# A change to a kernel

A Trainium2 kernel in raw Bass. Each change is traced through the code before it is run; then its result is given, and at the end why.

## The inputs

From the reference program:

~~~python
kernel_name = 'mk_xattn_ffn_d1_seqx_r4_2c03c5'
~~~

The reference program's inputs, by name, type and shape:

~~~text
x: float32 [2, 512, 1024]
pos_BxS: int32 [2, 512]
ctx_1024: float32 [2, 1024, 256]
L0_xattn_attn_read_w: float32 [256, 3, 4]
L0_xattn_attn_read_g: float32 [768]
L0_xattn_attn_read_b: float32 [768]
L0_xattn_qkv_w: float32 [3, 256, 256]
L0_xattn_attn_wod_w: float32 [264, 256]
L0_xattn_attn_wab_w: float32 [112, 256]
L0_xattn_attn_wab_b: float32 [112]
L0_xattn_attn_du_w: float32 [256, 8]
L0_xattn_attn_du_b: float32 [256]
L0_xattn_mlp_read_w: float32 [256, 2, 4]
L0_xattn_mlp_read_g: float32 [512]
L0_xattn_mlp_read_b: float32 [512]
L0_xattn_mlp_wod_w: float32 [264, 1024]
L0_xattn_mlp_wab_w: float32 [112, 1024]
L0_xattn_mlp_wab_b: float32 [112]
L0_xattn_mlp_du_w: float32 [256, 8]
L0_xattn_mlp_du_b: float32 [256]
L0_ffn_w1: float32 [3584, 1024]
L0_ffn_mean_w1: float32 [3584, 1024]
L0_ffn_w2: float32 [1024, 3584]
L0_ffn_mean_w2: float32 [1024, 3584]
L0_ffn_w3: float32 [3584, 1024]
L0_ffn_mean_w3: float32 [3584, 1024]
~~~

## The kernel

This version passes the check below. Parts that the changes do not touch are left out, as marked.

~~~python
from contextlib import ExitStack
import numpy as np
import concourse.bass as bass
from concourse import mybir
F32 = mybir.dt.float32
F32R = mybir.dt.float32r
BF16 = mybir.dt.bfloat16
I32 = mybir.dt.int32
ALU = mybir.AluOpType
ACT = mybir.ActivationFunctionType
AX = mybir.AxisListType
P = 128
BATCH, SEQ, HID = 2, 512, 1024
H, C, RH = 256, 4, 16
HS = H // RH
DR, M, NH = 8, 1024, 16
WAYS = (3, 2)
HD = H // NH
HALF = HD // 2
INTER = 3584
TILES = BATCH * SEQ // P
TPB = SEQ // P
HH = H // P
KF = HID // P
MT = M // P
JT = INTER // P
BANK = 512
NA = (C - 1) * RH
NAB = 2 * NA + RH
NZ = H + NAB + DR
EPS = 1e-5
SSM_EPS = 1e-5
MASKED = -1e30
TWO_PI_BITS = 9
LN_EXP = "natural_log_exp_and_others"
def two_pi_parts():
    left, parts = 2 * np.pi, []
    for _ in range(3):
        step = 2.0 ** (np.floor(np.log2(left)) - (TWO_PI_BITS - 1))
        parts.append(float(np.floor(left / step) * step))
        left -= parts[-1]
    return parts + [float(np.float32(left))]
class Steps:
    def __init__(self, eng, sem):
        self.eng, self.sem, self.n = eng, sem, 0
    def __call__(self, ins):
        ins.then_inc(self.sem, 1)
        self.n += 1
        return self.n
    def wait(self):
        self.eng.wait_ge(self.sem, self.n)
UNITS = 3 * JT
PARTS = 3
NB = HID // P
VW = HD + 1
VT = NH * VW + 32 - VW
QUADS = NH // 4
HALVES = 2
HQ = SEQ // HALVES
GROUPS = [(b, half, quad) for b in range(BATCH) for half in range(HALVES) for quad in range(QUADS)]
PIECES = {("S", 0): [(0, 1)], ("S", 1): [(3,), (2,)], ("T", 0): [(0, 1)], ("T", 1): [(0, 1), (2, 3)]}
def units_of(kind, g):
    return [(kind, g, n) for n in range(len(PIECES[kind, GROUPS[g][1]]))] if g < len(GROUPS) else []
SEQ_UNITS = units_of("S", 0)
# ... lines 65 to 69 left out
S_UNIT = [u for u, unit in enumerate(SEQ_UNITS) if unit[0] == "S"]
T_UNIT = [u for u, unit in enumerate(SEQ_UNITS) if unit[0] == "T"]
TURN = {u: n for found in (S_UNIT, T_UNIT) for n, u in enumerate(found)}
UNIT = {unit: u for u, unit in enumerate(SEQ_UNITS)}
def last_unit(kind, g):
    return UNIT[units_of(kind, g)[-1]]
def pieces(u):
    kind, g, n = SEQ_UNITS[u]
    half, at, found = GROUPS[g][1], 0, []
    for tile in PIECES[kind, half][n]:
        first = max(half * HQ, tile * P) - half * HQ
        cols = (tile + 1) * P if kind == "S" else HQ - first
        found.append((tile, at, cols, first))
        at += cols
    return found
RAT = [("PE", 1.48), ("DVE", 0.27), ("PE", 0.27), ("ACT", 0.26), ("PE", 0.59), ("ACT", 1.48), ("DVE", 1.52, 0.2),
       ("ACT", 0.83), ("DVE", 2.68, 0.25), ("POOL", 1.81), ("POOL", 0.72), ("DVE", 1.94, 1.94)]
WORK = {
# ... lines 88 to 108 left out
MEASURER = ("DVE", "DVE", "POOL")
DIFFERENCE = {"DVE": ("DVE", 1.22, 1.22), "POOL": ("POOL", 2.35)}
LATER, SOON = 42, 70
GATING = 2 * JT
ISSUE, LANDING, HOP, TABLE = 0.8, 1.6, 0.05, 1.3
AHEAD_OF = {"PE": 0.16, "DVE": 0.08, "ACT": 0.09, "POOL": 0.04, "SP": 0.0}
LOADED = {("front", 0, 0): 6.0, ("front", 1, 0): 8.0, ("front", 2, 0): 19.0, ("front", 3, 0): 21.0, ("front", 4, 0): 27.0,
          ("front", 5, 0): 29.0, ("diag", 0, 0): 14.0, ("front", 0, 13): 17.0, ("diag", 1, 0): 25.0}
HOLD = {("front", 4): (2, ("front", 5)), ("front", 6): (2, ("front", 10)), ("front", 11): (2, ("front", 12)),
# ... lines 118 to 123 left out
ATTENTION_BANKS = 4
EARLY_BANK = (4, 6, 0)
EARLY = len(EARLY_BANK)
LAST_COEF = 3
TURNED = {("front", 4): ("front", 6), ("back", 12): ("back", 14)}
def measurer(t):
    if t < SOON:
        return MEASURER[t % len(MEASURER)]
    return "DVE" if t - SOON in LATE_HERE.values() else "POOL"
def measured_by(engine, t):
    return sum(measurer(n) == engine for n in range(t + 1))
def engine_and_time(key):
    stage, t, part = key
    found = found_work(stage, t, part)
    slow = SLOW.get(found[0], 1.0)
    return found[0], slow * found[1], slow * (found[2] if len(found) > 2 else found[1] if found[0] == "POOL" else 0.0)
# ... lines 140 to 155 left out
    def after(*key):
        if key[1] >= 0:
            found.append(key)
# ... lines 159 to 161 left out
        after(stage, max([n for n in range(t) if measurer(n) == measurer(t)], default=-1), part)
# ... lines 163 to 289 left out
def lead(key):
    stage, t, part = key
    if stage in ("fill", "use", "weigh"):
        t = SEQ_UNITS[t][1]
    per = {"front": 2, "back": 2, "finish": 2, "row": 2, "norm": 2, "mlp": MT, "coef": 1, "raw": EARLY, "prep": EARLY,
           "early": EARLY, "measure": SOON, "ctx": 1, "diag": 1, "x": TILES}.get(stage, QUADS)
    ahead = AHEAD.get(stage, ())
    return (FIRST[stage][t // per] if stage in FIRST else 0.0) + (ahead[part] if part < len(ahead) else 0.0) + OWN.get(key, 0.0)
def phase_one_order():
# ... lines 299 to 331 left out
    def begin(at, us, way):
        if way:
            for a, b in shared:
                if a - (at + us - way) >= way:
                    break
                at = max(at, b - (us - way))
        return at
    def freed(n):
        return done.get(owner[n][1]) if owner[n] else 0.0
# ... lines 341 to 355 left out
    while ready:
# ... lines 357 to 377 left out
        if got:
            banks[key] = got
            had[key] = sorted({owner[n][0] for n in got if owner[n]})
            if stage == "fill":
                last = ("use", len(SEQ_UNITS) - 1, 0)
            elif stage == "weigh":
                last = ("out", SEQ_UNITS[t][1], 0)
# ... lines 385 to 390 left out
        if (stage, part) in TURNED:
            turned_had[key] = turned and turned[0]
            deps[stage, t, part + 1] += [turned[1]] if turned else []
            turned = (key, (TURNED[stage, part][0], t, TURNED[stage, part][1]))
        if stage in ("back", "finish") and not part:
            n = min((n for n in range(2) if not sets[n] or sets[n] + (11,) in done),
                    key=lambda n: done[sets[n] + (11,)] if sets[n] else 0.0)
# ... lines 398 to 409 left out
        for x in users[key]:
            left[x] -= 1
            if not left[x]:
                ready.add(x)
        order.append((engine,) + key)
    assert len(order) == len(nodes)
    return order, banks, had, turned_had, set_of, set_had, [who[0] for who in owner]
MEASURE_WEIGHT, PULL = 4.47, 0.00092
FIRST = {"back": (-2.4, -2.5, -3, -2.9), "coef": (8.6,), "ctx": (-4.9,), "diag": (28, 24.3), "early": (-22.7,),
         "fill": (6.8, 1.5, -1, 0.1), "finish": (-3.7, -3.8, -3.5, -15), "front": (-6.8, -7.1, -7.2, -8.5),
         "measure": (0.1,), "mlp": (-0.2, -3.2, -4.1, -2.7), "norm": (3.3, 0.5, -1.2, -6.6),
         "out": (-4, -5.1, -0.7, 5.7), "prep": (0.6,), "raw": (1.1,), "row": (-6, 3.2, 8.5, 6.4),
         "turnmax": (2.3, 4.9, 4.6, 0.5), "use": (-1.3, -1.7, -1.4, -2.3), "weigh": (3.1, 1.7, 0.3, -0.7), "x": (13.1,)}
AHEAD = {
         "back": (2.4, 5.4, 8.2, 3.3, 3.1, 9.3, 3.1, 1.9, 2.3, 3.8, 8.3, 2.7, 2.1, 2.8, 0.9, 2.4, 5, 3.1, 3.3, 1.8, 2.3),
         "coef": (-13.8, -20.2, 3.4), "ctx": (-4.7,), "diag": (-24.3,), "early": (6.8, 5.8, 5.8, -2.2), "fill": (0.1,),
         "finish": (1.7, 2.9, 5.8, 4.3, 3, 8.6, 2.5, 4.9, 8.4, 3.8, 0.8, 4, 1.1, 3.9, 1.3, -2.5, 2.5),
         "front": (8.1, 9.3, 8.2, 7.6, 30.4, 9.1, 10, 8.5, 7.5, 17.1, 8.6, 8.1, 7.5, 10.9, 7.5, 8.1, 8),
         "measure": (-1.9, 0.1, 0), "mlp": (-1.3, 5.4, 8.3), "norm": (0.3, -15.6, 2.2, 2.1), "out": (5.1,),
         "prep": (3.9, 0.5, -12.8), "raw": (1.2, 1, -0.5), "row": (8.6, 7.3, 18.3, 13.7), "turnmax": (-0.2, 7),
         "use": (2.1,), "weigh": (-1.1,), "x": (7.3,)}
OWN = {}
SLOW = {"PE": 0.99, "DVE": 1.116, "ACT": 1.024, "POOL": 0.98}
NAMES = ("w1", "w3", "w2")
GROUP = 2
NEED = [(which, g - back + kk) for g in range(0, JT + GROUP, GROUP) for kk, which, back in
        ((0, "w1", 0), (0, "w3", 0), (1, "w1", 0), (1, "w3", 0), (0, "w2", GROUP), (1, "w2", GROUP)) if 0 <= g - back < JT]
PLACE = {need: n for n, need in enumerate(NEED)}
LOADED_AFTER, SUMMED_IN = {5: 3, 6: 3, 7: 3, 8: 3, 9: 2}, {0: 1, 1: 2, 2: 3, 3: 3, 4: 3, 5: 2}
SUMMED, LATE_HERE = 6, {1: 2, 2: 5, 3: 8, 4: 11}
DIFFERED_AFTER = {5: 2, 6: 2, 7: 2, 8: 2, 9: 2}
RAWS, W13, W2 = 3, 3, 3
def bass_layer(nc: bass.Bass, d: dict, out: bass.AP):
    with ExitStack() as whole:
        def sem(name):
            return whole.enter_context(nc.semaphore(name))
        def sems(names):
            return [sem(n) for n in names.split()]
        def sb(stack, name, shape, dt=F32):
            return stack.enter_context(nc.sbuf_tensor(name, shape, dt))
        hid = sb(whole, "hid", [P, TILES, HID])
        ident = sb(whole, "ident", [P, P])
        coeff = sb(whole, "coeff", [P, 3])
        power = sb(whole, "power", [P, 3])
        x2_stat = sb(whole, "x2_stat", [P, TILES, 16])
        absum = sb(whole, "absum", [P, 3, JT])
        csum = sb(whole, "csum", [P, 3])
        ones = sb(whole, "ones", [P, P])
        quad = whole.enter_context(nc.psum_tensor("quad", [P, 4, BANK], F32))
        pairs = [whole.enter_context(nc.psum_tensor(f"pair{n}", [P, 2, BANK], F32)) for n in range(2)]
        banks = [quad[:, n, :] for n in range(4)] + [pairs[n // 2][:, n % 2, :] for n in range(4)]
        two_banks = [quad[:, 0:2, :], quad[:, 2:4, :], pairs[0][:, :, :], pairs[1][:, :, :]]
        attention = whole.enter_context(ExitStack())
        def sba(name, shape, dt=F32):
            return sb(attention, name, shape, dt)
# ... lines 465 to 506 left out
        between = whole.enter_context(ExitStack())
        sb(between, "before_late", [P, 4 * KF * SEQ + 2 * RAWS * HID + 2 * W13 * KF * P + 3 * HID])
        late = sb(between, "late", [P, W2, 2, HID])
        between.close()
        ffn = whole.enter_context(ExitStack())
        def sbf(name, shape, dt=F32):
            return sb(ffn, name, shape, dt)
        xnT = [[sbf(f"xnT_{p}0", [P, KF, SEQ], F32R) for p in ("hi", "lo")]]
        raws = [[sbf(f"raw_{k}{n}", [P, HID]) for k in ("w", "base")] for n in range(RAWS)]
        w13 = [[sbf(f"w13_{p}{n}", [P, KF, P], F32R) for p in ("hi", "lo")] for n in range(W13)]
        works = [sbf("work0", [P, HID])]
# ... lines 518 to 526 left out
        def split(j):
            return last_ht[j % GROUP] if j >= JT - GROUP else tuple(x[:, :] for x in ht[j % GROUP])
        def weight_of(j):
            if j == JT - 1:
                return tuple(x[:, :, :].rearrange("p a b -> p (a b)") for x in w13[(2 * JT - 1) % W13])
            return tuple(x[:, :] for x in w2[j % W2])
        def measured(t):
            if t >= SOON:
                return tuple(late[:, (t - SOON) % W2, k, :] for k in range(2))
            if t % PARTS == 0:
                return part[:, 0, :], part[:, 1, :]
            n = t % PARTS - 1
            if t < LATER:
                return tuple(ctxw[:, n, k, :] for k in range(2))
            if t < SOON:
                return tuple(big[0][:, 4 * n + 2 * k:4 * n + 2 * k + 2, :].rearrange("p a b -> p (a b)") for k in range(2))
        ld_const, ld_win0, ld_wqkv, ld_wr0, ld_wr1, ld_win1, ld_ctx, ld_again = sems(
            "ld_const ld_win0 ld_wqkv ld_wr0 ld_wr1 ld_win1 ld_ctx ld_again")
        ld_x = [sem(f"ld_x{t}") for t in range(TILES)]
        ld_part = [sem(f"ld_part{n}") for n in range(PARTS)]
        ld_late = [sem(f"ld_late{n}") for n in range(W2)]
        ld_raw = [sem(f"ld_raw{n}") for n in range(RAWS)]
        stored = [sem(f"stored{n}") for n in range(3)]
        pe_step, act_step, dve_step, pool_step = sems("pe_step act_step dve_step pool_step")
        consts, angle, sines, rope_ok, masks = sems("consts angle sines rope_ok masks")
        fr_var, fr_pow, fr_nrm, fr_ln, fr_xt, fr_x, fr_ymm = sems("fr_var fr_pow fr_nrm fr_ln fr_xt fr_x fr_ymm")
        fr_var3, fr_pow3, fr_nrm3, fr_yn = sems("fr_var3 fr_pow3 fr_nrm3 fr_yn")
        fr_yt, fr_yT, fr_qkv, fr_qb, fr_wide, fr_qt, fr_q = sems("fr_yt fr_yT fr_qkv fr_qb fr_wide fr_qt fr_q")
        at_s, at_m, at_nm, at_q, at_t, at_p, at_pv, at_ev = sems("at_s at_m at_nm at_q at_t at_p at_pv at_ev")
        rw_t, rw_o, rw_ot, rw_y, eyes, diags = sems("rw_t rw_o rw_ot rw_y eyes diags")
        ro_mm, ro_b, ro_bt, ro_dl, ro_low, ro_sp, ro_z, ro_a, ro_A, ro_q, ro_s, ro_skip, ro_h = (
            sems(f"{k}0 {k}1") for k in
            "ro_mm ro_b ro_bt ro_dl ro_low ro_sp ro_z ro_a ro_A ro_q ro_s ro_skip ro_h".split())
        bk_xt, bk_x, bk_ymm, bk_var, bk_pow, bk_nrm, bk_yn, bk_yt, bk_in = sems(
            "bk_xt bk_x bk_ymm bk_var bk_pow bk_nrm bk_yn bk_yt bk_in")
        ml_mm, ml_s, ml_g = sems("ml_mm ml_s ml_g")
        bk_v, fi_v, fi_q, fi_x, fi_var, fi_pow, fi_ok = sems("bk_v fi_v fi_q fi_x fi_var fi_pow fi_ok")
        me_dve, me_pool, me_abs, c_ones, c_sum, c_mm, c_ok = sems("me_dve me_pool me_abs c_ones c_sum c_mm c_ok")
        n_wk, n_t, n_hi, n_lo = sems("n_wk n_t n_hi n_lo")
        f_diff, f_sign, f_w, f_hi, f_lo = sems("f_diff f_sign f_w f_hi f_lo")
        g_mm, g_silu, g_mul, g_hhi, g_hlo, o_mm, o_acc = sems("g_mm g_silu g_mul g_hhi g_hlo o_mm o_acc")
        order, banks_of, had, turned_had, set_of, set_had, had_last = phase_one_order()
        acts = [key for key in order if key[0] == "ACT" and key[1] != "measure"]
        table_after = {a[2]: b[1] != "mlp" for a, b in zip(acts, acts[1:]) if a[1] == "mlp"}
        def bank_of(*key):
            return banks[banks_of[key][0]]
        def banks2_of(*key):
            return two_banks[banks_of[key][0] // 2]
        def banks_free(eng, *key):
            readers_through(eng, had[key])
        def readers_through(eng, users):
            for stage, t, part in users:
                if stage == "front":
                    eng.wait_ge({4: fr_x, 6: fr_yn, 11: fr_yT, 13: fr_qb, 15: fr_q}[part], t + 1)
                elif stage == "fill":
                    eng.wait_ge(at_m, len(S_UNIT))
                    eng.wait_ge(at_p, len(T_UNIT))
                elif stage == "turnmax":
                    eng.wait_ge(at_q, t + 1)
                elif stage == "weigh":
                    eng.wait_ge(at_ev, SEQ_UNITS[t][1] + 1)
                elif stage == "row":
                    eng.wait_ge(rw_y, t + 1)
                elif stage == "back" and part:
                    eng.wait_ge({12: bk_x, 14: bk_yn, 19: bk_in}[part], t + 1)
                elif stage in ("back", "finish"):
# ... lines 593 to 599 left out
        def turned_free(eng, *key):
            if turned_had[key]:
                stage, t, part = turned_had[key]
                eng.wait_ge({"front": fr_ymm, "back": bk_ymm}[stage], t + 1)
        def set_free(eng, stage, t):
            if set_had[stage, t]:
                stage, t = set_had[stage, t]
                n = ("back", "finish").index(stage)
                eng.wait_ge(ro_h[n], t + 1)
                eng.wait_ge(ro_skip[n], t + 1)
        def gate_bank(u, b):
            return EARLY_BANK[u] + b if u < EARLY else 4 + 2 * ((u - EARLY) % 2) + b
        def gate_turn(u, b):
            return EARLY * b + u + 1 if u < EARLY else 2 * u + b + 1
        def gate_free(eng, u):
            if u >= EARLY:
                before = u - EARLY if u < EARLY + 2 else u - 2
                if before % 2:
                    eng.wait_ge(g_mul, before + 1)
                else:
                    eng.wait_ge(g_silu, before + 2)
        def by_channel(t):
            return hid[:, t, :].rearrange("p (k c j) -> p c k j", c=C, j=32)
        def front_read(t, o):
            return banks2_of("front", t, 6)[:, :, 0:384].rearrange("p hh (k o j) -> p hh k o j", k=4, o=3)[:, :, :, o, :]
        def back_read(t, o):
            return bank_of("back", t, 14).rearrange("p (k o j) -> p k o j", k=NB, o=2)[:, :, o, :]
        def x_at(t):
            if t < 3:
                return probs[t // 2][:, :, :].rearrange("p a b -> p (a b)")[:, t % 2 * HID:(t % 2 + 1) * HID]
            if t == 3:
                return inT[:, :, :].rearrange("p a b -> p (a b)")
            return inner[:, 4 * (t % 2):4 * (t % 2) + 4, :].rearrange("p a b -> p (a b)")
        def rows_of(turned, t):
            return turned[:, :, t % TPB * P:(t % TPB + 1) * P]
        def turned_rows(t):
            return banks2_of("norm", t, 1).rearrange("p a (b c) -> p (a b) c", b=4)
        def again_turn(t):
            return 16 * (t + 1)
        def attention_over(eng):
            eng.wait_ge(at_pv, len(T_UNIT))
            eng.wait_ge(rw_t, TILES)
        def phase_one_over(eng):
            eng.wait_ge(me_abs, SOON)
            eng.wait_ge(c_ok, 1)
            eng.wait_ge(fi_ok, TILES)
            eng.wait_ge(fi_x, TILES)
        block = whole.enter_context(nc.Block())
        @block.sync
        def _(sp):
            def load_raw(n):
                which, j = NEED[n]
                w, base = raws[n % RAWS]
                sp.dma_start(w[:, :], d[which][j]).then_inc(ld_raw[n % RAWS], 16)
                sp.dma_start(base[:, :], d["mean_" + which][j]).then_inc(ld_raw[n % RAWS], 16)
            sp.dma_start(ident[:, :], d["ident"]).then_inc(ld_const, 16)
            sp.dma_start(cmask, d["cmask"]).then_inc(ld_const, 16)
            sp.dma_start(pos_i[:, :], d["pos"]).then_inc(ld_const, 16)
            sp.dma_start(inv[:, :], d["inv_freq"]).then_inc(ld_const, 16)
            sp.dma_start(gb[:, :, :, :], d["gb"]).then_inc(ld_const, 16)
            for t in range(TPB):
                sp.dma_start(x_at(t), d["x"][t]).then_inc(ld_x[t], 16)
                if t == 1:
                    sp.dma_start(w_in[0], d["w_in0"]).then_inc(ld_win0, 16)
                    sp.dma_start(wqkv[:, :, :], d["wqkv"]).then_inc(ld_wqkv, 16)
            sp.dma_start(w_in[1], d["w_in1"]).then_inc(ld_win1, 16)
            for t in (TPB, TPB + 1):
                sp.dma_start(x_at(t), d["x"][t]).then_inc(ld_x[t], 16)
            for n, ld in enumerate((ld_wr0, ld_wr1)):
                sp.dma_start(wcat[n][:, :, :], d[f"wcat{n}"]).then_inc(ld, 16)
                sp.dma_start(bias_ab[n][:, :], d[f"bias_ab{n}"]).then_inc(ld, 16)
                sp.dma_start(dut[n][:, :], d[f"dut{n}"]).then_inc(ld, 16)
            for engine, stage, t, part in order:
                if engine != "SP":
                    continue
                if stage == "measure":
# ... lines 676 to 678 left out
                    if t == LATER:
                        sp.wait_ge(at_pv, TURN[last_unit("T", len(GROUPS) // 2 - 1)] + 1)
                    w, base = measured(t)
                    sp.dma_start(w, d[NAMES[n]][j]).then_inc(ld_part[t % PARTS], 16)
                    sp.dma_start(base, d["mean_" + NAMES[n]][j]).then_inc(ld_part[t % PARTS], 16)
                elif stage == "ctx":
                    sp.wait_ge(me_abs, LATER)
# ... lines 686 to 698 left out
            t = SOON
            for n in range(EARLY, len(NEED)):
                sp.wait_ge(f_lo, n - RAWS + 1)
                load_raw(n)
                for _ in range(LOADED_AFTER.get(n, 0)):
                    if t == SOON:
                        phase_one_over(sp)
                    elif t >= SOON + W2:
                        sp.wait_ge(me_abs, t - W2 + 1)
                    which, j = divmod(t, JT)
                    w, base = measured(t)
                    sp.dma_start(w, d[NAMES[which]][j]).then_inc(ld_late[(t - SOON) % W2], 16)
                    sp.dma_start(base, d["mean_" + NAMES[which]][j]).then_inc(ld_late[(t - SOON) % W2], 16)
                    t += 1
            for t in range(TILES):
                sp.wait_ge(o_acc, (JT // GROUP - 1) * 2 * TILES + 2 * t + 2)
                sp.dma_start(out[t], works[t % 3][:, :]).then_inc(stored[t % 3], 16)
            for n in range(3):
                sp.wait_ge(stored[n], 16 * len(range(n, TILES, 3)))
        @block.tensor
        def _(pe):
            def turn_blocks(source, blocks, target):
                for k in range(blocks):
                    a = pe.transpose(target[:, k // 4, (k % 4) * P:(k % 4 + 1) * P], source(k), ident[:, :])
                return a
            def turn_hid(t, target):
                return turn_blocks(lambda k: hid[:, t, k * P:(k + 1) * P], NB, target)
# ... lines 726 to 773 left out
            def turn_max(g):
                target = bank_of("turnmax", g, 0)
                pe.wait_ge(at_m, TURN[last_unit("S", g)] + 1)
                banks_free(pe, "turnmax", g, 0)
                for i in range(TPB // HALVES):
                    a = pe.transpose(target[:, i * P:(i + 1) * P], negwide[:, i, :], ident[:, :])
                a.then_inc(at_nm, 1)
# ... lines 781 to 849 left out
            def passes(stat, mov):
                return [(stat[0], mov[0]), (stat[1], mov[0]), (stat[0], mov[1])]
            def gate(u, b, ks):
                for k in ks:
                    for n, (ww, xx) in enumerate(passes(w13[u % W13], xnT[b])):
                        a = pe.matmul(banks[gate_bank(u, b)], ww[:, k, :], xx[:, k, :],
                                      start=k == 0 and n == 0, stop=k == KF - 1 and n == 2)
                if k == KF - 1:
                    a.then_inc(g_mm, 1)
            def outputs(g):
                pe.wait_ge(f_lo, PLACE["w2", GROUP * g + GROUP - 1] + 1)
                for t in range(TILES):
                    pe.wait_ge(g_hlo, (GROUP * g + GROUP - 1) * 2 + t // TPB + 1)
# ... lines 863 to 881 left out
            for engine, stage, t, part in order:
# ... lines 883 to 942 left out
                elif stage == "early":
                    if part == 0:
                        pe.wait_ge(f_lo, t + 1)
                        pe.wait_ge(n_lo, TPB)
                        banks_free(pe, "early", t, 0)
                    gate(t, 0, range(2 * part, 2 * part + 2))
            for g in range(JT // GROUP):
# ... lines 950 to 954 left out
                for s in range(EARLY if g == 0 else 0, 4):
                    u = 4 * g + s
                    pe.wait_ge(f_lo, PLACE[("w1", "w3")[u % 2], u // 2] + 1)
                    gate_free(pe, u)
                    for b in range(BATCH):
# ... lines 960 to 968 left out
        def _(act):
            step = Steps(act, act_step)
            def front(t, part):
                b, col = t // TPB, (t % TPB) * P
                if part == 3:
                    st = stats["ln"][t % 2]
                    act.wait_ge(fr_nrm, t + 1)
                    act.activation(by_channel(t), x_at(t).rearrange("p (c k j) -> p c k j", c=C, j=32), ACT.Identity,
                                   bias=st[:, 14:15], scale=st[:, 15:16]).then_inc(fr_ln, 1)
                elif part == 5:
                    act.wait_ge(fr_xt, t + 1)
# ... lines 980 to 1001 left out
                elif part == 16:
                    source = banks2_of("front", t, 15)
                    act.wait_ge(fr_qt, t + 1)
                    for n in range(2):
                        a = act.activation(big[b][:, 4 * n:4 * n + 4, col:col + P],
                                           source[:, n, :].rearrange("p (a b) -> p a b", a=4), ACT.Copy,
                                           scale=(HD ** -0.5, 1.0)[n])
                    a.then_inc(fr_q, 1)
            def exponentials(u):
                cols = sum(piece[2] for piece in pieces(u))
                act.wait_ge(at_t, TURN[u] + 1)
                if TURN[u] >= 2:
                    act.wait_ge(at_pv, TURN[u] - 1)
                act.activation(probs[TURN[u] % 2][:, :, 0:cols], quad[:, :, 0:cols], ACT.Exp).then_inc(at_p, 1)
            def weighed(g):
                b, half, heads = GROUPS[g]
                act.wait_ge(at_pv, TURN[last_unit("T", g)] + 1)
                if g == 0:
                    act.wait_ge(diags, 2)
                if b:
                    act.wait_ge(rw_t, (half + 1) * (TPB // HALVES))
                act.activation(oT[:, heads, half * HQ:(half + 1) * HQ], bank_of("weigh", UNIT["T", g, 0], 0)[:, 0:HQ], ACT.Copy
                               ).then_inc(at_ev, 1)
            def row(t, part):
                if part == 3:
                    act.wait_ge(rw_ot, t + 1)
                    if t:
                        act.wait_ge(ro_mm[0], t)
                    act.activation(oyT[:, :, :], bank_of("row", t, 0)[:, 0:H].rearrange("p (a b) -> p a b", a=HH), ACT.Copy
                                   ).then_inc(rw_y, 1)
            def rat_out(n, stage, t, part):
# ... lines 1033 to 1035 left out
                if part == 3:
                    act.wait_ge(ro_bt[n], t + 1)
                    act.activation(dl[0:DR, :], bank[0:DR, NZ:NZ + P], ACT.Copy).then_inc(ro_dl[n], 1)
                elif part == 5:
                    act.wait_ge(ro_low[n], t + 1)
                    act.activation(ez[:, 0:H], low, ACT.Abs)
                    step(act.activation(ez[:, H:], bb[:, 0:NA], ACT.Abs))
                    step.wait()
                    step(act.activation(ez[:, :], ez[:, :], ACT.Exp, scale=-1.0))
                    step.wait()
                    act.activation(ez[:, :], ez[:, :], ACT.Ln, bias=1.0).then_inc(ro_sp[n], 1)
                elif part == 7:
                    act.wait_ge(ro_a[n], t + 1)
                    act.activation(aa[:, :], aa[:, :], ACT.Exp, scale=-1.0).then_inc(ro_A[n], 1)
            def sum_up(t):
                n, k = divmod(t, JT)
                w = measured(t)[0]
                if measurer(t) == "DVE":
                    act.wait_ge(me_dve, measured_by("DVE", t))
                else:
                    act.wait_ge(me_pool, measured_by("POOL", t))
                act.activation(w, w, ACT.Abs, accum_out=absum[:, n, k:k + 1]).then_inc(me_abs, 1)
            def sign(n):
                w = raws[n % RAWS][0]
                act.wait_ge(f_diff, n + 1)
                act.activation(w[:, :], w[:, :], ACT.Sign).then_inc(f_sign, 1)
            def upper(n):
                which, j = NEED[n]
                act.wait_ge(f_w, n + 1)
                if which == "w2":
                    if j == JT - 1:
                        act.wait_ge(g_mm, gate_turn(2 * JT - 1, 1))
                    elif j >= W2:
                        act.wait_ge(o_mm, 2 * TILES * ((j - W2) // GROUP + 1))
                    else:
                        act.wait_ge(me_abs, UNITS)
                    hi = weight_of(j)[0]
                else:
                    u = 2 * j + (which == "w3")
                    if u >= W13:
                        act.wait_ge(g_mm, gate_turn(u - W13, 1))
                    hi = w13[u % W13][0][:, :, :].rearrange("p a b -> p (a b)")
                act.activation(hi, raws[n % RAWS][0][:, :], ACT.Copy).then_inc(f_hi, 1)
            def norm(t, part):
                if part == 0:
                    act.wait_ge(fi_ok, t + 1)
                    if t == 0:
                        attention_over(act)
# ... lines 1084 to 1087 left out
                    act.activation(works[t % 2][:, :].rearrange("p (c k j) -> p c k j", c=C, j=32), by_channel(t), ACT.Identity,
                                   bias=x2_stat[:, t, 14:15], scale=x2_stat[:, t, 15:16]).then_inc(n_wk, 1)
                else:
                    act.wait_ge(n_t, t + 1)
                    if t == 0:
                        act.wait_ge(me_abs, SOON)
                    elif t == TPB:
                        act.wait_ge(ml_g, BATCH * HALVES * MT)
                        act.wait_ge(me_abs, SOON)
                    act.activation(rows_of(xnT[t // TPB][0], t), turned_rows(t), ACT.Copy).then_inc(n_hi, 1)
            act.wait_ge(angle, 1)
            act.activation(whole_sin, ang, ACT.Sin)
            act.activation(half_sin, ang, ACT.Sin, scale=0.5).then_inc(sines, 1)
            act.preload_act_table_set(LN_EXP)
            act.wait_ge(consts, 8)
            act.wait_ge(ld_const, 80)
            act.wait_ge(rope_ok, 1)
            for engine, stage, t, part in order:
# ... lines 1106 to 1115 left out
                elif stage == "back":
                    if part < 12:
                        rat_out(0, stage, t, part)
                    elif part == 18:
# ... lines 1120 to 1123 left out
                        for o in range(2):
                            a = act.activation(yn2[:, o, :].rearrange("p (k j) -> p k j", j=32), back_read(t, o),
                                               ACT.Identity, bias=st[:, 2 + o:3 + o], scale=st[:, o:o + 1])
                        a.then_inc(bk_yn, 1)
                    elif part == 20:
# ... lines 1129 to 1133 left out
                        for k in range(2 * HH):
                            g, hh = divmod(k, HH)
                            a = act.activation(inT[:, k, col:col + P], bank_of(stage, t, 19)[:, k * P:(k + 1) * P], ACT.Identity,
                                               bias=gb[:, hh, 3 + g, 1:2], scale=gb[:, hh, 3 + g, 0:1])
                        a.then_inc(bk_in, 1)
                elif stage == "mlp":
# ... lines 1140 to 1148 left out
                elif stage == "raw":
                    sign(t)
                elif stage == "prep":
                    upper(t)
                elif stage == "norm":
                    norm(t, part)
                elif stage == "measure":
                    sum_up(t)
            def split_upper(j):
                for b in range(BATCH):
                    act.wait_ge(g_mul, 2 * j + b + 1)
                    if j >= JT - GROUP:
                        act.wait_ge(g_mm, gate_turn(2 * (JT - GROUP) + 1 + j % GROUP, 1))
                    elif j >= GROUP and b == 0:
                        act.wait_ge(o_mm, 2 * TILES * (j // GROUP))
                    act.activation(split(j)[0][:, b * SEQ:(b + 1) * SEQ], held[j % GROUP][:, b * SEQ:(b + 1) * SEQ], ACT.Copy
                                   ).then_inc(g_hhi, 1)
            phase_one_over(act)
            t = SOON
            for n, (which, j) in enumerate(NEED):
                if n == SUMMED:
                    split_upper(j - GROUP)
                if EARLY <= n + 2 < len(NEED):
                    upper(n + 2)
                if which == "w1" and j >= GROUP and n != SUMMED:
                    split_upper(j - GROUP)
                elif which == "w2" and JT - 2 * GROUP <= j < JT - GROUP:
                    split_upper(j + GROUP)
                for b in range(BATCH):
                    if which == "w1":
                        act.wait_ge(g_mm, gate_turn(2 * j, b))
                        if j:
                            act.wait_ge(g_mul, 2 * j - 1 + b)
                        act.activation(sgf[b][:, :], banks[gate_bank(2 * j, b)], ACT.Silu).then_inc(g_silu, 1)
                    if b == 0 and n + RAWS < len(NEED):
                        sign(n + RAWS)
                for _ in range(SUMMED_IN.get(n, 0)):
                    sum_up(t)
                    t += 1
        @block.vector
        def _(dve):
            step = Steps(dve, dve_step)
            def chained(ins):
                step(ins)
                step.wait()
            def spread_rows(found, st, done):
                for n in range(2):
                    a = dve.bn_stats(st[:, 6 * n:6 * n + 6], found[:, n * BANK:(n + 1) * BANK])
                step(a)
                step.wait()
                chained(dve.bn_aggr(st[:, 12:14], st[:, 0:12]))
                dve.tensor_scalar(st[:, 15:16], st[:, 13:14], EPS, None, ALU.add).then_inc(done, 1)
            def shift_rows(st, done):
                dve.scalar_tensor_tensor(st[:, 14:15], st[:, 12:13], -1.0, st[:, 15:16], ALU.mult, ALU.mult).then_inc(done, 1)
            def shift_reads(st, ways, done):
                mean = st[:, 18:18 + 2 * ways].rearrange("p (o two) -> p two o", two=2)[:, 0, :]
                dve.scalar_tensor_tensor(st[:, ways:2 * ways], mean, -1.0, st[:, 0:ways], ALU.mult, ALU.mult).then_inc(done, 1)
            def spread_reads(found, st, done):
                ways = len(found)
                for o in range(ways):
                    a = dve.bn_stats(st[:, 6 * o:6 * o + 6], found[o])
                step(a)
                step.wait()
                for o in range(ways):
                    a = dve.bn_aggr(st[:, 18 + 2 * o:20 + 2 * o], st[:, 6 * o:6 * o + 6])
                chained(a)
                var = st[:, 18:18 + 2 * ways].rearrange("p (o two) -> p two o", two=2)[:, 1, :]
                dve.tensor_scalar(st[:, 0:ways], var, EPS, None, ALU.add).then_inc(done, 1)
            def front(t, part):
                if part == 0:
# ... lines 1219 to 1233 left out
                elif part == 14:
# ... lines 1235 to 1250 left out
                    dve.tensor_tensor(wideqk[:, :, 0:HD], wideqk[:, :, 0:HD], swung.rearrange("p (g f) -> p g f", f=HD),
                                      ALU.add).then_inc(fr_wide, 1)
            def maxima(u):
                kind, g, n = SEQ_UNITS[u]
                dve.wait_ge(at_s, TURN[u] + 1)
                if g:
                    dve.wait_ge(at_nm, g)
                for i, at, cols, first in pieces(u):
                    found = negwide[:, i % (TPB // HALVES), :].rearrange("p (r j) -> p r j", j=32)[:, :, HD:HD + 1]
                    a = dve.tensor_reduce(found.rearrange("p r j -> p (r j)"), quad[:, :, at:at + cols], AX.X, ALU.max,
                                          negate=True)
                a.then_inc(at_m, 1)
            def lowered(g):
                b, half, heads = GROUPS[g]
                rows = big[b][:, heads, half * HQ:(half + 1) * HQ]
                dve.wait_ge(at_nm, g + 1)
                dve.tensor_tensor(rows, rows, bank_of("turnmax", g, 0)[:, 0:HQ], ALU.add).then_inc(at_q, 1)
            def row(t, part):
                if part == 1:
                    sums = bank_of("row", t, 0).rearrange("p (h j) -> p h j", j=32)
                    dve.wait_ge(rw_t, t + 1)
                    chained(dve.reciprocal(rsum[:, :], sums[:, :, HD:HD + 1].rearrange("p h j -> p (h j)")))
                    if t:
                        dve.wait_ge(rw_ot, t)
                    dve.tensor_tensor(o_sb[:, :].rearrange("p (h f) -> p h f", f=HD), sums[:, :, 0:HD],
                                      rsum[:, :].unsqueeze(2).to_broadcast([P, NH, HD]), ALU.mult).then_inc(rw_o, 1)
            def rat_out(n, stage, t, part):
# ... lines 1278 to 1282 left out
                def by_cg(x):
                    return x.rearrange("p (c g) -> p c g", c=C - 1).unsqueeze(3).to_broadcast(wide)
                def by_gs(x):
                    return x.rearrange("p (g s) -> p g s", s=HS).unsqueeze(1).to_broadcast(wide)
                if part == 1:
                    dve.wait_ge(ro_mm[n], t + 1)
                    set_free(dve, stage, t)
                    dve.wait_ge((ld_wr0, ld_wr1)[n], 48)
                    dve.tensor_tensor(bb[:, :], bank[:, H:NZ], bias_ab[n][:, :], ALU.add).then_inc(ro_b[n], 1)
                elif part == 6:
                    ez = aa[:, 0:H + NA]
                    dve.wait_ge(ro_sp[n], t + 1)
                    dve.scalar_tensor_tensor(delta, delta, 0.0, ez[:, 0:H], ALU.max, ALU.add)
                    dve.scalar_tensor_tensor(nega[:, :], bb[:, 0:NA], 0.0, ez[:, H:], ALU.max, ALU.add).then_inc(ro_z[n], 1)
                    dve.wait_ge(ro_z[n], t + 1)
                    dve.tensor_tensor(aa[:, :].rearrange("p (c g s) -> p c g s", c=C - 1, s=HS), by_gs(delta), by_cg(nega[:, :]),
# ... lines 1299 to 1313 left out
                elif part == 11:
# ... lines 1315 to 1317 left out
                    if n == 1:
                        dve.wait_ge(fi_q, t + 1)
                    dve.tensor_tensor(ha, ha, q[:, :].rearrange("p (c k j) -> p c k j", c=C - 1, j=32), ALU.add).then_inc(ro_h[n], 1)
            def sums(t):
                some = slice(2 * t, 2 + t)
                dve.wait_ge(me_abs, (GATING, UNITS)[t])
                dve.tensor_reduce(csum[:, some], absum[:, some, :], AX.X, ALU.add).then_inc(c_sum, 1)
            def coefficients(t, bank):
                some = slice(2 * t, 2 + t)
                dve.wait_ge(c_mm, t + 1)
                dve.tensor_scalar(coeff[:, some], bank[:, some], float(1.0 / (INTER * HID)), None, ALU.mult).then_inc(c_ok, 1)
            def whole_weight(n):
                which, j = NEED[n]
                k = NAMES.index(which)
                w, base = raws[n % RAWS]
                dve.wait_ge(f_sign, n + 1)
                dve.scalar_tensor_tensor(w[:, :], w[:, :], coeff[:, k:k + 1], base[:, :], ALU.mult, ALU.add).then_inc(f_w, 1)
            def lower(n):
                which, j = NEED[n]
                dve.wait_ge(f_hi, n + 1)
                if which == "w2":
                    hi, lo = weight_of(j)
                else:
                    hi, lo = (x[:, :, :].rearrange("p a b -> p (a b)") for x in w13[(2 * j + (which == "w3")) % W13])
                dve.tensor_tensor(lo, raws[n % RAWS][0][:, :], hi.bitcast(F32), ALU.subtract).then_inc(f_lo, 1)
            dve.wait_ge(ld_const, 80)
            dve.tensor_copy(identb[:, :], ident[:, :]).then_inc(masks, 1)
# ... lines 1345 to 1363 left out
            chained(dve.tensor_tensor(eye[:, :], eye[:, :], ident[:, 64:96], ALU.add))
            dve.tensor_tensor(eye[:, :], eye[:, :], ident[:, 96:128], ALU.add).then_inc(eyes, 1)
            for engine, stage, t, part in order:
                if engine != "DVE":
# ... lines 1368 to 1422 left out
                elif stage == "measure":
                    w, base = measured(t)
                    dve.wait_ge(ld_part[t % PARTS], 32 * (t // PARTS + 1))
                    dve.tensor_tensor(w, w, base, ALU.subtract).then_inc(me_dve, 1)
                elif stage == "prep":
                    if part == 0:
# ... lines 1429 to 1451 left out
            def split_lower(j):
                hi, lo = split(j)
                for b in range(BATCH):
                    cols = slice(b * SEQ, (b + 1) * SEQ)
                    dve.wait_ge(g_hhi, 2 * j + b + 1)
                    dve.tensor_tensor(lo[:, cols], held[j % GROUP][:, cols], hi[:, cols].bitcast(F32), ALU.subtract
                                      ).then_inc(g_hlo, 1)
            phase_one_over(dve)
            for n, (which, j) in enumerate(NEED):
# ... lines 1461 to 1465 left out
                if EARLY <= n + 2 < len(NEED):
                    whole_weight(n + 2)
                if which == "w1":
                    if EARLY <= n + 2 < len(NEED):
                        lower(n + 2)
                    if j >= GROUP and n != SUMMED:
                        split_lower(j - GROUP)
                elif which == "w3":
                    u = 2 * j + 1
                    for b in range(BATCH):
# ... lines 1476 to 1479 left out
                        dve.tensor_tensor(held[j % GROUP][:, b * SEQ:(b + 1) * SEQ], sgf[b][:, :], banks[gate_bank(u, b)],
                                          ALU.mult).then_inc(g_mul, 1)
                        if b == 0 and n + 2 < len(NEED):
                            lower(n + 2)
                else:
                    for k in range(TILES):
                        t, half = divmod(j % GROUP * TILES + k, 2)
                        accumulate(j // GROUP, t, half)
                        if k == 2 and n + 2 < len(NEED):
                            lower(n + 2)
                        elif k == 3 and JT - 2 * GROUP <= j < JT - GROUP:
                            split_lower(j + GROUP)
                if n in LATE_HERE:
                    t = SOON + LATE_HERE[n]
                    w, base = measured(t)
                    dve.wait_ge(ld_late[(t - SOON) % W2], 32 * ((t - SOON) // W2 + 1))
                    dve.tensor_tensor(w, w, base, ALU.subtract).then_inc(me_dve, 1)
        @block.gpsimd
        def _(pool):
            step = Steps(pool, pool_step)
            def rat_out(n, stage, t, part):
                q, skip = (wr[set_of[stage, t]][k] for k in ("q", "s"))
                ha, last = by_channel(t)[:, 0:3, :, :], by_channel(t)[:, 3, :, :]
                if part == 9:
                    pool.wait_ge(ro_q[n], t + 1)
                    if n == 0:
                        pool.tensor_tensor(ha, ha, q[:, :].rearrange("p (c k j) -> p c k j", c=C - 1, j=32), ALU.subtract
                                           ).then_inc(bk_v, 1)
                    else:
                        pool.wait_ge(fi_v, t + 1)
                        pool.wait_ge(ld_again, again_turn(t))
                        pool.tensor_tensor(q[:, :], q[:, :], qk_xa[:, 0:3 * H], ALU.add).then_inc(fi_q, 1)
                elif part == 10:
                    pool.wait_ge(ro_s[n], t + 1)
                    if n == 1:
                        pool.wait_ge(fi_x, t + 1)
                    pool.tensor_tensor(last, last, skip[:, :].rearrange("p (k j) -> p k j", j=32), ALU.add).then_inc(ro_skip[n], 1)
            def factors(r, done):
                pool.tensor_tensor(r, r, power[:, 0:r.shape[1]], ALU.pow).then_inc(done, 1)
            def measure(t):
                w, base = measured(t)
                pool.tensor_tensor(w, w, base, ALU.subtract).then_inc(me_pool, 1)
            def difference(n):
                w, base = raws[n % RAWS]
                pool.wait_ge(ld_raw[n % RAWS], 32 * (n // RAWS + 1))
                pool.tensor_tensor(w[:, :], w[:, :], base[:, :], ALU.subtract).then_inc(f_diff, 1)
            pool.memset(power[:, :], -0.5).then_inc(consts, 1)
            pool.wait_ge(consts, 1)
            pool.memset(ones[:, :], 1.0).then_inc(c_ones, 1)
            for n in range(2):
                pool.memset(wr[n]["dl"][:, :], 1.0).then_inc(consts, 1)
            pool.memset(vaug[:, :, :], 1.0).then_inc(consts, 1)
            pool.memset(negwide[:, :, :], 0.0).then_inc(consts, 1)
            pool.memset(wideqk[:, 0:NH, HD:], 0.0).then_inc(consts, 1)
            pool.memset(wideqk[:, NH:, HD + 1:], 0.0).then_inc(consts, 1)
            pool.memset(wideqk[:, NH:, HD:HD + 1], 1.0).then_inc(consts, 1)
            for engine, stage, t, part in order:
                if engine != "POOL":
                    continue
                if stage == "front":
                    if part == 1:
                        pool.wait_ge(fr_var, t + 1)
                        factors(stats["ln"][t % 2][:, 15:16], fr_pow)
                    else:
                        pool.wait_ge(fr_var3, t + 1)
                        factors(stats["front"][t % 2][:, 0:3], fr_pow3)
                elif stage == "back":
                    if part < 12:
                        rat_out(0, stage, t, part)
                    else:
                        pool.wait_ge(bk_var, t + 1)
                        factors(stats["back"][t % 2][:, 0:2], bk_pow)
                elif stage == "finish":
                    rat_out(1, stage, t, part)
                    if part == 15:
                        pool.wait_ge(fi_var, t + 1)
                        factors(x2_stat[:, t, 15:16], fi_pow)
                    elif part == 13:
                        last = by_channel(t)[:, 3, :, :]
                        pool.wait_ge(bk_xt, t + 1)
                        pool.wait_ge(ld_again, again_turn(t))
                        pool.tensor_tensor(last, last, qk_xa[:, 3 * H:].rearrange("p (k j) -> p k j", j=32), ALU.add
                                           ).then_inc(fi_x, 1)
                elif stage == "measure":
                    pool.wait_ge(ld_part[t % PARTS], 32 * (t // PARTS + 1))
                    measure(t)
                elif stage == "raw":
                    difference(t)
            t = SOON
            for n in range(EARLY, len(NEED)):
                difference(n)
                for _ in range(DIFFERED_AFTER.get(n, 0)):
                    t += measurer(t) == "DVE"
                    pool.wait_ge(ld_late[(t - SOON) % W2], 32 * ((t - SOON) // W2 + 1))
                    measure(t)
                    t += 1
def _h_order(a, axis):
    a = np.moveaxis(a, axis, 0)
    a = a.reshape(HS, RH, *a.shape[1:]).swapaxes(0, 1).reshape(H, *a.shape[1:])
    return np.moveaxis(a, 0, axis)
def _f_order(a, axis):
    a = np.moveaxis(a, axis, 0)
    a = a.reshape(HS, RH, C, *a.shape[1:]).transpose(2, 1, 0, *range(3, a.ndim + 2)).reshape(HID, *a.shape[1:])
    return np.moveaxis(a, 0, axis)
def _tiles(a):
    return a.reshape(-1, P, *a.shape[1:]).swapaxes(0, 1)
def _device_arrays(x, pos, ctx, rat_in, rat_out, ffn):
    d = {"x": _f_order(x.reshape(TILES * P, HID), 1).reshape(TILES, P, HID), "pos": pos.reshape(TILES, P).T}
    in_w = np.concatenate([_h_order(rat_in["attn_w"], 0), _h_order(rat_in["mlp_w"], 0)], axis=1)
    for n, part in enumerate(np.split(in_w, [WAYS[0]], axis=1)):
        d[f"w_in{n}"] = np.tile(part.transpose(2, 1, 0), (P, 1, 1, 1))
    gamma = np.concatenate([rat_in["attn_g"], rat_in["mlp_g"]]).reshape(5, H)
# ... lines 1592 to 1596 left out
    for n, w in enumerate(rat_out):
        ab, bias = w["wab"], w["wab_b"]
        def by_c(a):
            return a.reshape(RH, C - 1, *a.shape[1:]).swapaxes(0, 1).reshape(a.shape)
# ... lines 1601 to 1603 left out
        d[f"bias_ab{n}"] = np.tile(row, (P, 1))
# ... lines 1605 to 1614 left out
    d["inv_freq"] = np.tile((np.float32(1) / np.power(np.float32(10000), half)).astype(np.float32), (P, 1))
    return {k: np.ascontiguousarray(v) for k, v in d.items()}
def kernel(**inputs):
    import concourse.bacc as bacc
    from concourse.bass_utils import run_bass_kernel_spmd
    i = {k: np.asarray(v) for k, v in inputs.items()}
    a = {k[len("L0_xattn_"):]: v for k, v in i.items() if k.startswith("L0_xattn_")}
    d = _device_arrays(
        i["x"], i["pos_BxS"], i["ctx_1024"],
# ... lines 1624 to 1630 left out
    aps = {k: nc.dram_tensor(f"in_{k}", v.shape, mybir.dt.from_np(v.dtype), kind="ExternalInput").ap() for k, v in d.items()}
    out = nc.dram_tensor("out", (TILES, P, HID), F32, kind="ExternalOutput").ap()
# ... lines 1633 to 1637 left out
~~~

## The check

Each version is built for the chip and then run in the instruction-level simulator with its race detector on. The run must end, and the outputs must be finite and agree with the reference within bounds. A version can fail by a data race, a semaphore race, a deadlock, NaN or inf, wrong values, a read of memory that it has not written, or a refusal by the build. The simulator fills memory that was never written with NaN and refuses most reads of bytes that still belong to an earlier tile.

## Change 1, to the kernel above

~~~diff
--- before.py
+++ after.py
@@ -437,7 +437,7 @@
 PLACE = {need: n for n, need in enumerate(NEED)}
 LOADED_AFTER, SUMMED_IN = {5: 3, 6: 3, 7: 3, 8: 3, 9: 2}, {0: 1, 1: 2, 2: 3, 3: 3, 4: 3, 5: 2}
 SUMMED, LATE_HERE = 6, {1: 2, 2: 5, 3: 8, 4: 11}
-DIFFERED_AFTER = {5: 2, 6: 2, 7: 2, 8: 2, 9: 2}
+DIFFERED_AFTER = {3: 2, 4: 2, 5: 2, 6: 2, 7: 2}
 RAWS, W13, W2 = 3, 3, 3
 def bass_layer(nc: bass.Bass, d: dict, out: bass.AP):
     with ExitStack() as whole:
@@ -563,7 +563,8 @@
         bk_v, fi_v, fi_q, fi_x, fi_var, fi_pow, fi_ok = sems("bk_v fi_v fi_q fi_x fi_var fi_pow fi_ok")
         me_dve, me_pool, me_abs, c_ones, c_sum, c_mm, c_ok = sems("me_dve me_pool me_abs c_ones c_sum c_mm c_ok")
         n_wk, n_t, n_hi, n_lo = sems("n_wk n_t n_hi n_lo")
-        f_diff, f_sign, f_w, f_hi, f_lo = sems("f_diff f_sign f_w f_hi f_lo")
+        f_diff, f_neg, f_sign, f_w, f_hi, f_lo = sems("f_diff f_neg f_sign f_w f_hi f_lo")
+        ld_add = [sem(f"ld_add{n}") for n in range(RAWS)]
         g_mm, g_silu, g_mul, g_hhi, g_hlo, o_mm, o_acc = sems("g_mm g_silu g_mul g_hhi g_hlo o_mm o_acc")
         order, banks_of, had, turned_had, set_of, set_had, had_last = phase_one_order()
         acts = [key for key in order if key[0] == "ACT" and key[1] != "measure"]
@@ -650,7 +651,8 @@
             def load_raw(n):
                 which, j = NEED[n]
                 w, base = raws[n % RAWS]
-                sp.dma_start(w[:, :], d[which][j]).then_inc(ld_raw[n % RAWS], 16)
+                if n < EARLY:
+                    sp.dma_start(w[:, :], d[which][j]).then_inc(ld_raw[n % RAWS], 16)
                 sp.dma_start(base[:, :], d["mean_" + which][j]).then_inc(ld_raw[n % RAWS], 16)
             sp.dma_start(ident[:, :], d["ident"]).then_inc(ld_const, 16)
             sp.dma_start(cmask, d["cmask"]).then_inc(ld_const, 16)
@@ -1057,8 +1059,15 @@
                 act.activation(w, w, ACT.Abs, accum_out=absum[:, n, k:k + 1]).then_inc(me_abs, 1)
             def sign(n):
                 w = raws[n % RAWS][0]
-                act.wait_ge(f_diff, n + 1)
+                if n < EARLY:
+                    act.wait_ge(f_diff, n + 1)
+                else:
+                    act.wait_ge(ld_add[n % RAWS], 16 * (n // RAWS))
                 act.activation(w[:, :], w[:, :], ACT.Sign).then_inc(f_sign, 1)
+            def negative(n):
+                w, base = raws[n % RAWS]
+                act.wait_ge(ld_raw[n % RAWS], 32 + 16 * (n // RAWS))
+                act.activation(w[:, :], base[:, :], ACT.Copy, scale=-1.0).then_inc(f_neg, 1)
             def upper(n):
                 which, j = NEED[n]
                 act.wait_ge(f_w, n + 1)
@@ -1168,6 +1177,8 @@
             for n, (which, j) in enumerate(NEED):
                 if n == SUMMED:
                     split_upper(j - GROUP)
+                if n + RAWS < len(NEED):
+                    negative(n + RAWS)
                 if EARLY <= n + 2 < len(NEED):
                     upper(n + 2)
                 if which == "w1" and j >= GROUP and n != SUMMED:
@@ -1180,8 +1191,8 @@
                         if j:
                             act.wait_ge(g_mul, 2 * j - 1 + b)
                         act.activation(sgf[b][:, :], banks[gate_bank(2 * j, b)], ACT.Silu).then_inc(g_silu, 1)
-                    if b == 0 and n + RAWS < len(NEED):
-                        sign(n + RAWS)
+                if n + RAWS < len(NEED):
+                    sign(n + RAWS)
                 for _ in range(SUMMED_IN.get(n, 0)):
                     sum_up(t)
                     t += 1
@@ -1521,8 +1532,12 @@
                 pool.tensor_tensor(w, w, base, ALU.subtract).then_inc(me_pool, 1)
             def difference(n):
                 w, base = raws[n % RAWS]
-                pool.wait_ge(ld_raw[n % RAWS], 32 * (n // RAWS + 1))
+                pool.wait_ge(ld_raw[n % RAWS], 32)
                 pool.tensor_tensor(w[:, :], w[:, :], base[:, :], ALU.subtract).then_inc(f_diff, 1)
+            def added(n):
+                which, j = NEED[n]
+                pool.wait_ge(f_neg, n - EARLY + 1)
+                pool.dma_start(raws[n % RAWS][0][:, :], d[which][j], accum_op=ALU.add).then_inc(ld_add[n % RAWS], 16)
             pool.memset(power[:, :], -0.5).then_inc(consts, 1)
             pool.wait_ge(consts, 1)
             pool.memset(ones[:, :], 1.0).then_inc(c_ones, 1)
@@ -1567,7 +1582,7 @@
                     difference(t)
             t = SOON
             for n in range(EARLY, len(NEED)):
-                difference(n)
+                added(n)
                 for _ in range(DIFFERED_AFTER.get(n, 0)):
                     t += measurer(t) == "DVE"
                     pool.wait_ge(ld_late[(t - SOON) % W2], 32 * ((t - SOON) // W2 + 1))
~~~

### Trace

1. The hunks, in order.
 - `DIFFERED_AFTER` moves from keys 5..9 to 3..7: the place where Pool measures the late units (t = 70..83, buffers `late`).
 - New semaphores `f_neg` and `ld_add[0..2]`.
 - `load_raw`: for n >= 3 only `base` is loaded, so `ld_raw` gains 16, not 32.
 - `sign`: for n >= 3 it waits on `ld_add`. New `negative(n)` on ACT writes -base into `w`.
 - The ACT loop calls `negative(n + RAWS)` before `upper`; `sign(n + RAWS)` moves behind the `b` loop.
 - Pool: `difference` waits for 32; `added(n)` is an accumulating DMA into `w`, in place of `difference(n)` for n >= 3.

2. Constants. EARLY = 3, RAWS = 3, W2 = 3, SOON = 70, UNITS = 84. NEED begins w1 0, w3 0, w1 1, w3 1, w1 2, w3 2, w1 3, w3 3, w2 0, w2 1; its length is 84. Pool used to measure ten late units: all but 72, 75, 78, 81, which `LATE_HERE` gives to DVE. The new table still sums to ten: after n = 3: 70, 71; n = 4: 73, 74; n = 5: 76, 77; n = 6: 79, 80; n = 7: 82, 83. The skip `t += measurer(t) == "DVE"` lands correctly each time.

3. Counts of `ld_raw`. Slot 0: n = 0 gives 32, n = 3 gives 48, n = 6 gives 64. `negative` waits for `32 + 16 * (n // RAWS)`: 48, 64, and at n = 83 (slot 2) 32 + 432 = 464, after 27 later loads. These match. Can increments of two loads mix? `load_raw(n)` waits `f_lo >= n - 2`, so `lower(n - 3)` is over, and that follows the earlier wait on the slot through sign, whole_weight and upper. Each threshold therefore has one set of increments. `difference` with n < 3 needs 32, both early DMAs; the third comes only after `f_lo`.

4. Counts of `ld_add` and `f_neg`. `added(3)` makes slot 0 reach 16, and `sign(3)` waits 16 * 1; n = 83 waits 432 = 27 * 16. `added(n)` waits `f_neg >= n - 2`: n = 3 needs 1, and ACT issues `negative(3)`, `negative(4)`, ... in order. A second DMA on a slot follows `negative(n + 3)`, hence the earlier sign. One DMA per slot semaphore is in flight.

5. Contents and orders of `w`. The negative is written under `f_neg`, the DMA adds d, ACT takes the sign under `ld_add`, and DVE computes `w * coeff + base`. The value -base + weight equals the old weight - base in fp32, equal operands included. Is `w` still being read when `negative(6)` overwrites slot 0? Its last readers of n = 3 are `upper(3)` and `lower(3)`; SP issues base 6 only at `f_lo >= 4`, and ACT waits for that load. Is `base` overwritten while `negative` reads it? The next load waits for `lower`, which follows `f_neg`, the DMA, `sign` and `whole_weight` in one chain. The Trainium skill's page on DMA warns that an accumulate reads its destination and writes later with nothing held in between; here no other access of `w` lies between `f_neg` and the full `ld_add` count.

6. Legality. The same page ties accumulate to GpSimd's software path, and the call is `pool.dma_start`. No cast appears: the old SP load of the same source into the same F32 tile was plain. The ACT Copy with a scale occurs elsewhere (`fr_q`). Four more semaphores on roughly 137 stay below the 256 on the core, of which some are reserved. No SBUF tensor is added. The constructor in `kernel` is left out, so the descriptor scratch for Pool DMA cannot be read here; no printed line removes it.

7. Start of the ring of waits. SP loads 3, 4, 5 at `f_lo` 1, 2, 3, all from the "prep" stage, then late 70, 71, 72 behind n = 5. ACT trip 0: `negative(3)`, silu, `sign(3)` needs `added(3)`; `sum_up(70)` needs Pool's 70, which now follows `added(3)`. Satisfied. Under the old table 70 would follow `added(5)`, which needs ACT trip 2; the table change avoids that ring.

8. Trip 1: `negative(4)`, `upper(3)` needs `whole_weight(3)`, DVE trip 1, needing `sign(3)` of trip 0. `sign(4)` needs `added(4)`, behind 70 and 71, both loaded. `sum_up(71)`, then 72 from DVE trip 1. Trip 2: `sign(5)` needs `added(5)`, behind Pool's 73, 74. SP loads those after `load_raw(6)`, which needs `f_lo` 4 = `lower(3)`, DVE trip 1, and `me_abs` 71, 72, met by trips 0 and 1. The trip's sums 73, 74, 75 follow; 75 comes from DVE trip 2.

9. Trip 3: `sign(6)` sits behind 76, 77; SP needs `f_lo` 5 (`lower(4)`, DVE trip 2) and `me_abs` 74, 75, from trip 2. Trip 4: `sign(7)` sits behind 79, 80; SP needs `f_lo` 6 (DVE trip 3) and `me_abs` 77, 78, from trip 3. Trip 5: `sign(8)` sits behind 82, 83; SP needs `f_lo` 7 (DVE trip 4) and `me_abs` 80, 81, from trip 4. Trip 5 then sums 82 and 83, making 84 for `upper(8)` in trip 6. No wait points forward.

10. Steady state. `negative(n + 3)` now stands before `upper(n + 2)`, and needs `lower(n)`, issued in DVE trip n - 2. Does that trip need anything from ACT trip n? At n = 10, `lower(10)` stands in DVE trip 8 after accumulates, which need `outputs(0)`. The printed part of `outputs` needs `f_lo` 10 (`lower(9)`, DVE trip 7) and `g_hlo` of j = 1, whose upper split is in ACT trip 6. The full bodies of `outputs` and `accumulate` are partly left out. At the tail, trip 80 calls `negative(83)`, needing `lower(80)` from DVE trip 78; trips 81..83 call none. The ring stays open.

11. Moving `sign` behind both silus: does silu b = 1 need `sign(n + 3)`? It needs `g_mm` of the present unit, whose weights end at `lower(n)`, and `g_mul` up to 2j, from the preceding w3. Only `whole_weight(n + 3)`, in DVE trip n + 1, needs the sign. Closed.

12. Weighing. No fault follows from the printed lines. The riskiest new access is the Pool DMA's read and write of `w`, closed before by `pool.wait_ge(f_neg, n - EARLY + 1)` and after by the `ld_add` wait in `sign`. What remains is hidden construction, such as scratch for Pool DMA. The forecast is a pass.

Verdict before the run: it passes the check (chance of passing: 83 in 100).

### Result

The version passed the check. It also gave the right result on a Trainium2 chip.

## Why change 1 passed

A near version deadlocked:

~~~text
DeadlockException: Deadlock detected!
simulate(): machine quiescent with 9 timeline(s) still parked — deadlock:
  Core 0: ACT waits for PL, PL waits for ACT.
  Core 0: ACT is stuck at I-8094 (Activation, kernel.py:1059): me_pool (Sem215) is 23 and must be >= 24. PL I-11834 (TensorTensor, kernel.py:1532) would add 1, but comes 2 instructions after I-11830, where PL is stuck; 9 more instructions would add to it.
  Core 0: PL is stuck at I-11830 (DMACopy, kernel.py:1540): f_neg (Sem226) is 1 and must be >= 2. ACT I-8096 (Activation, kernel.py:1070) would add 1, but comes 1 instruction after I-8094, where ACT is stuck; 79 more instructions would add to it.
[cut]
~~~

From that version to this one:

~~~diff
--- before.py
+++ after.py
@@ -438,5 +438,5 @@
 LOADED_AFTER, SUMMED_IN = {5: 3, 6: 3, 7: 3, 8: 3, 9: 2}, {0: 1, 1: 2, 2: 3, 3: 3, 4: 3, 5: 2}
 SUMMED, LATE_HERE = 6, {1: 2, 2: 5, 3: 8, 4: 11}
-DIFFERED_AFTER = {5: 2, 6: 2, 7: 2, 8: 2, 9: 2}
+DIFFERED_AFTER = {3: 2, 4: 2, 5: 2, 6: 2, 7: 2}
 RAWS, W13, W2 = 3, 3, 3
 def bass_layer(nc: bass.Bass, d: dict, out: bass.AP):
~~~

The place where it could most easily break is the order on two in-order queues. Pool's `added(n)` waits for `f_neg`, which ACT raises once per trip. ACT's `sum_up(t)` waits for `me_pool`, which Pool raises between its `added` calls. `DIFFERED_AFTER = {3: 2, 4: 2, 5: 2, 6: 2, 7: 2}` keeps them aligned: Pool measures 70 right after `added(3)`, which needs only `negative(3)` of ACT trip 0, and `sum_up(70)` closes that trip.

The near version differs only in that line, with first key 5. Pool then runs `added(3)`, `added(4)`, `added(5)` before 70. In the message ACT waits for `me_pool` 24. Pool measures 23 units below 70, so the 24th is unit 70 in trip 0. Pool waits for `f_neg` 2, which is `added(4)`; `negative(4)` belongs to trip 1, behind the stuck sum. Each waits for the other. The "79 more" and "9 more" fit 81 negatives and ten late Pool measures.

The deciding rule is from the code and the message: an engine that waits in order cannot reach the later increment its partner needs.

The accumulate itself is fenced by the `f_neg` wait before and the full `ld_add` count after, as the Trainium skill's DMA page asks. The result includes a correct chip run.

The trace in hindsight. Step 7 decided it. It named the exact ring: under the old table 70 follows `added(5)`, while `sum_up(70)` stands in ACT trip 0. The message shows Pool stopping one call earlier, at `added(4)`, which is the same ring. Steps 8 and 9 carry the new table through units 71 to 83, and their `f_lo` and `me_abs` values recount correctly. 

Step 10 rested on partly hidden `outputs` and `accumulate`, and step 6 on the hidden constructor in `kernel`; the pass settles both for this run, and the chip result covers the accumulating Pool DMA. Step 12 ranked the memory access on `w` as riskiest, though the near run shows that the queue order was the tighter place.

To carry over. When a change makes a queue wait on a second engine's per-trip increment, recheck every other job interleaved on that queue: write each trip of both engines side by side, and see that work the second engine needs in trip n stands before any wait that only its trip n + 1 can satisfy.
